# A change to a kernel

A Trainium2 kernel in raw Bass for eight cores. Each change is traced through the code before it is run; then its result is given, and at the end why.

## The inputs

From the reference program:

~~~python
kernel_name = 'mk_audio_tower_d4_tok_audfeat768_r4_a8b6ac'
~~~

The reference program's inputs, by name, type and shape, before any split over the cores:

~~~text
x: float32 [64, 64, 192]
L0_tok_w_down: float32 [192, 96]
L0_tok_b_down: float32 [96]
L0_tok_w_conv: float32 [96, 1, 4]
L0_tok_b_conv: float32 [96]
L0_tok_w_up: float32 [96, 192]
L0_tok_b_up: float32 [192]
L0_attn_in_proj_weight: float32 [576, 192]
L0_attn_in_proj_bias: float32 [576]
L0_attn_logit_scale: float32 [12, 1, 1]
L0_attn_head_scale: float32 [12, 1, 1]
L0_attn_out_w: float32 [192, 192]
L0_attn_out_b: float32 [192]
L0_ffn_gate_w: float32 [192, 8]
L0_ffn_gate_b: float32 [8]
L0_ffn_w1: float32 [8, 192, 768]
L0_ffn_b1: float32 [8, 768]
L0_ffn_w2: float32 [8, 768, 192]
L0_ffn_b2: float32 [8, 192]
L1_attn_qkv_w: float32 [576, 192]
L1_attn_qkv_b: float32 [576]
L1_attn_proj_w: float32 [192, 192]
L1_attn_proj_b: float32 [192]
L1_ffn_Wqk: float32 [192, 384]
L1_ffn_bqk: float32 [384]
L1_ffn_Wv: float32 [3, 192, 64]
L1_ffn_bv: float32 [3, 64]
L1_ffn_conv_w: float32 [64, 1, 3]
L1_ffn_conv_b: float32 [64]
L1_ffn_glob: float32 [4, 64]
L1_ffn_pos_bias: float32 [64, 64]
L1_ffn_Wg1: float32 [192, 32]
L1_ffn_bg1: float32 [32]
L1_ffn_Wg2: float32 [32, 3]
L1_ffn_bg2: float32 [3]
L1_ffn_Wp: float32 [192, 192]
L1_ffn_bp: float32 [192]
L2_attn_W_real: float32 [8, 192, 32]
L2_attn_W_imag: float32 [8, 192, 32]
L2_attn_pw1: float32 [8, 16, 192]
L2_attn_pb1: float32 [8, 16]
L2_attn_pw2: float32 [8, 16]
L2_attn_pb2: float32 [8]
L2_attn_m_real: float32 [8, 64, 32]
L2_attn_m_imag: float32 [8, 64, 32]
L2_attn_values: float32 [8, 64, 192]
L2_attn_gate_w: float32 [8, 1536]
L2_attn_gate_b: float32 [8]
L2_attn_out_w: float32 [192, 192]
L2_attn_out_b: float32 [192]
L2_attn_beta: float32 []
L2_attn_P_real: float32 [32, 32]
L2_attn_P_imag: float32 [32, 32]
L2_attn_C_real: float32 [32, 32]
L2_attn_C_imag: float32 [32, 32]
L2_attn_enc_r_w: float32 [32, 192]
L2_attn_enc_i_w: float32 [32, 192]
L2_attn_r_out_w: float32 [192, 64]
L2_attn_r_out_b: float32 [192]
L2_attn_ew1: float32 [3, 192, 192]
L2_attn_eb1: float32 [3, 192]
L2_attn_eg: float32 [3, 192]
L2_attn_ebt: float32 [3, 192]
L2_attn_ew2: float32 [3, 192, 192]
L2_attn_eb2: float32 [3, 192]
L2_attn_rw1: float32 [16, 192]
L2_attn_rb1: float32 [16]
L2_attn_rw2: float32 [3, 16]
L2_attn_rb2: float32 [3]
L2_ffn_router_w: float32 [8, 192]
L2_ffn_w1: float32 [8, 512, 192]
L2_ffn_w2: float32 [8, 192, 512]
L3_attn_w_qkv: float32 [576, 192]
L3_attn_w_proj: float32 [192, 192]
L3_attn_b_proj: float32 [192]
L3_ffn_router_w: float32 [5, 192]
L3_ffn_router_b: float32 [5]
L3_ffn_gate_w: float32 [5, 192, 256]
L3_ffn_up_w: float32 [5, 192, 256]
L3_ffn_down_w: float32 [5, 256, 192]
~~~

## The kernel

This version passes the check below. Parts that the changes do not touch are left out, as marked.

~~~python
from contextlib import ExitStack
import numpy as np
import concourse.bass as bass
from concourse import mybir
from concourse.alu_op_type import AluOpType as ALU
F32 = mybir.dt.float32
I32 = mybir.dt.int32
ACT = mybir.ActivationFunctionType
AX = mybir.AxisListType
P = 128
D = 192
C = 96
# ... lines 13 to 15 left out
T = TOK // P
CORES = 8
OWN = T // CORES
BANK = 512
# ... lines 20 to 29 left out
        self.sem = ctx.enter_context(nc.semaphore(name))
        self.primed, self.base = primed, 0
    def after(self, n):
        return self.base + self.primed + n
    def room(self, n):
        return self.base + n
    def passed(self, n):
        self.base += n
class Chain:
    def __init__(self, nc, ctx, name):
        self.sem = ctx.enter_context(nc.semaphore(name))
# ... lines 41 to 49 left out
class Core:
    def __init__(self, nc, ctx, dram):
# ... lines 52 to 54 left out
        self.T = T
        self.H = self.keep("residual", [P, T, D])
        self.ident = self.keep("identity", [P, P])
        self.ones = self.keep("ones", [P, P])
# ... lines 59 to 61 left out
        self.ps = ctx.enter_context(nc.psum_tensor("psum", [P, 8, BANK], F32))
# ... lines 63 to 77 left out
    def landing(self, name):
        if name not in self.landings:
            self.landings[name] = Count(self.nc, self.ctx, name)
        return self.landings[name]
# ... lines 82 to 86 left out
    def weights(self, mem, tag, names):
        self.w[tag] = {n: mem.enter_context(self.nc.sbuf_tensor(f"{tag}_{n}", list(self.dram[f"{tag}_{n}"].shape), F32)) for n in names}
        self.parts[tag] = self.landing(f"{tag}_weights_loaded")
# ... lines 90 to 95 left out
def norm_and_project(k, outs, loads, tag):
    nc, ps = k.nc, k.ps
    loaded = k.landing("constants_loaded")
    ones_ready, xn_ready, var_ready, std_ready = (k.count(n) for n in ("ones_ready", "xn_ready", "var_ready", "std_ready"))
    xn_transposed, xt_ready, projected = (k.count(n) for n in ("xn_transposed", "xt_ready", "projected"))
    with ExitStack() as mem:
        XN, XT = k.buffer(mem, "xn_tiles", [P, OWN, D]), k.buffer(mem, "xt_tiles", [P, OWN, NC, P])
        mv, rstd = k.mv[:, 0:OWN, :], k.rstd[:, 0:OWN]
        with nc.Block() as block:
# ... lines 105 to 110 left out
            def _(dve):
# ... lines 112 to 118 left out
                for t in range(OWN):
                    dve.tensor_scalar(XN[:, t, :], k.H[:, t, :], mv[:, t, 0:1], rstd[:, t:t + 1], ALU.subtract,
                                      ALU.mult).then_inc(xn_ready.sem, 1)
            @block.tensor
            def _(pe):
                for t in range(OWN):
                    pe.wait_ge(xn_ready.sem, xn_ready.after(t + 1))
                    for c in range(NC):
                        last = pe.transpose(ps[0:C, t, c * P:(c + 1) * P], XN[:, t, c * C:(c + 1) * C], k.ident[:, :])
# ... lines 128 to 153 left out
class Router:
    def __init__(self, k, L, E, kind, mem, lower=None, top=1, bank=0, own=None):
        self.own = own or k.T
        self.k, self.L, self.E, self.kind, self.lower, self.top, self.bank = k, L, E, kind, lower, top, bank
# ... lines 158 to 168 left out
    def vector(self, dve):
# ... lines 170 to 203 left out
        if kind == "balanced":
            dve.wait_ge(self.load_summed.sem, self.load_summed.after(1))
            dve.tensor_scalar(load_e[:, :], self.k.ps[:, self.bank, 0:E], -1.0, 1.0 - 0.9, ALU.add, ALU.mult).then_inc(self.load_used.sem, 1)
# ... lines 207 to 221 left out
    def tensor(self, pe):
        if self.kind == "balanced":
            pe.wait_ge(self.load_ready.sem, self.load_ready.after(1))
            pe.matmul(self.k.ps[:, self.bank, 0:self.E], self.k.ones[:, :], self.load_e[:, :], start=True,
# ... lines 226 to 232 left out
def experts(k, E, F, xt, w1, w2, W, func, router, tag, w1_up=None):
    nc, ps = k.nc, k.ps
    NF = F // P
    N = min(BANK, k.T * P)
# ... lines 237 to 243 left out
    per_chunk = 1 if w1_up is None else 2
    ring = 4 // per_chunk
    with ExitStack() as mem:
        hid = k.buffer(mem, "hidden", [P, 2, NF, N])
        gate = k.buffer(mem, "gate", [P, 2, N]) if w1_up is not None else None
        with nc.Block() as block:
            @block.tensor
            def _(pe):
                router.tensor(pe)
                for g in range(G):
                    def first(e):
                        for f in range(NF):
                            n = e * NF + f
                            pe.wait_ge(hidden_ready.sem, g * (E * NF) + (hidden_ready.base + hidden_ready.primed - ring + n + 1))
                            for m, w in enumerate((w1,) if w1_up is None else (w1, w1_up)):
# ... lines 259 to 262 left out
                    def second(e):
                        pe.wait_ge(hidden_ready.sem, g * (E * NF) + hidden_ready.after((e + 1) * NF))
                        for j in range(J):
                            if router.kind == "balanced" and e == 0 and 4 + j == router.bank:
# ... lines 267 to 279 left out
            def _(act):
                router.scalar(act)
                for g in range(G):
                    for e in range(E):
                        if w1_up is None:
                            act.wait_ge(expert_out.sem, g * (E * J) + expert_out.room((e + 1) * J))
                        for f in range(NF):
                            n = e * NF + f
                            act.wait_ge(hidden_in.sem, g * (E * NF) + hidden_in.after(n + 1))
                            if w1_up is None:
                                act.activation(hid[:, e % 2, f, :], ps[:, n % ring, 0:N], func).then_inc(hidden_ready.sem, 1)
                            else:
                                act.wait_ge(hidden_ready.sem, g * (E * NF) + (hidden_ready.base + hidden_ready.primed - 2 + n + 1))
                                act.activation(gate[:, n % 2, :], ps[:, (n % ring) * 2, 0:N], func).then_inc(gate_ready.sem, 1)
            @block.vector
            def _(dve):
                router.vector(dve)
                for g in range(G):
                    def up(e):
                        dve.wait_ge(expert_out.sem, g * (E * J) + expert_out.room((e + 1) * J))
                        for f in range(NF):
                            n = e * NF + f
                            dve.wait_ge(gate_ready.sem, g * (E * NF) + gate_ready.after(n + 1))
                            dve.tensor_tensor(hid[:, e % 2, f, :], gate[:, n % 2, :], ps[:, (n % ring) * 2 + 1, 0:N],
                                              ALU.mult).then_inc(hidden_ready.sem, 1)
                    def add(e):
                        for j in range(J):
                            t = g * J + j
                            h = k.H[:, bass.ds(t, 1), :]
                            dve.wait_ge(expert_added.sem, g * (E * J) + expert_added.room(e * J + j + 1))
                            dve.wait_ge(expert_out.sem, g * (E * J) + expert_out.after(e * J + j + 1))
                            dve.scalar_tensor_tensor(h, ps[:, 4 + j, 0:D], W[:, bass.ds(t, 1), e:e + 1], h, ALU.mult,
                                                     ALU.add).then_inc(expert_added.sem, 1)
                    if w1_up is not None:
                        up(0)
                    for e in range(E):
                        if w1_up is not None and e + 1 < E:
                            up(e + 1)
                        add(e)
    hidden_in.passed(G * E * NF)
    hidden_ready.passed(G * E * NF)
    expert_out.passed(G * E * J)
    expert_added.passed(G * E * J)
    if w1_up is not None:
        gate_ready.passed(G * E * NF)
def moe(k, tag, E, F, kind, top, func, gated=False, second=None, alongside=()):
    w = k.w[tag]
    with ExitStack() as mem:
        sb = lambda name, shape: mem.enter_context(k.nc.sbuf_tensor(f"{tag}_{name}", shape, F32))
        xt, W = sb("xt", [P, NC, OWN * P]), sb("weights", [P, k.T, E])
        route_tiles(k, tag, W[:, :, :], xt, alongside)
        chooser = Router(k, W[:, :, :], E, kind, mem, w["lower"], top, bank=7, own=OWN)
# ... lines 332 to 340 stand in the diff
    chooser = Router(k, W[:, :, :], FE, "argmax", mem, w["lower"], 1)
    k.weights(mem, "f0b", ("w2",))
    with nc.Block() as block:
        @block.sync
        def _(sp):
            k.fetch(sp, "f0b")
        @block.vector
        def _(dve):
            chooser.vector(dve)
        @block.scalar
        def _(act):
            chooser.scalar(act)
    chooser.finished()
    owner_no = mem.enter_context(nc.sbuf_tensor("f0_owner_no", [P, SLOTS], I32))
    slot_places(k, mem, W, *(w[n] for n in ("lower", "before", "floors", "slot_no")), k.token_row, owner_no)
    slot_experts(k, mem, XN, k.token_row, owner_no, w1, k.w["f0b"]["w2"])
def slot_places(k, mem, W, lower, before, floors, slot_no, pos, owner_no):
    nc, ps = k.nc, k.ps
    sb = lambda name, shape: mem.enter_context(nc.sbuf_tensor(f"f0_{name}", shape, F32))
    ranks_in = k.count("ranks_in")
    scan = [sb(f"scan{n}", [P, T, FE]) for n in range(2)]
    tot, rank = sb("tile_totals", [P, T, FE]), sb("rank", [P, T, FE])
    full = sb("tile_filled", [P, FE, T])
    slots, starts, ends = sb("slots_of", [P, FE]), sb("starts", [P, FE]), sb("ends", [P, FE])
    prior = sb("prior", [P, FE, FE])
    past, owner = sb("past", [P, SLOTS, FE]), sb("owner", [P, SLOTS])
    pos_f = sb("pos_f", [P, T])
    flat = W[:, :, :].rearrange("p t e -> p (t e)")
    with nc.Block() as block:
        @block.tensor
        def _(pe):
            pe.matmul(ps[:, 0, 0:T * FE], before[:, :], flat, start=True, stop=True)
            pe.matmul(ps[:, 1, 0:T * FE], k.ones[:, :], flat, start=True, stop=True).then_inc(ranks_in.sem, 1)
        @block.vector
        def _(dve):
            link = lambda ins: k.dve(dve, ins)
            k.dve.start()
            dve.wait_ge(ranks_in.sem, ranks_in.after(1))
            link(dve.tensor_copy(tot[:, :, :].rearrange("p t e -> p (t e)"), ps[:, 1, 0:T * FE]))
            now, step, n = tot, 1, 0
            while step < T:
                new = scan[n % 2]
                dve.tensor_copy(new[:, 0:step, :], now[:, 0:step, :])
                link(dve.tensor_tensor(new[:, step:T, :], now[:, step:T, :], now[:, 0:T - step, :], ALU.add))
                now, step, n = new, step * 2, n + 1
            counts = now[:, T - 1, :]
            link(dve.tensor_tensor(full[:, :, :], counts.unsqueeze(2).broadcast_to([P, FE, T]),
                                   floors[:, :].unsqueeze(1).broadcast_to([P, FE, T]), ALU.is_gt))
            link(dve.tensor_reduce(slots[:, :], full[:, :, :], AX.X, ALU.add))
            link(dve.tensor_tensor(prior[:, :, :], lower[:, :].rearrange("p (e j) -> p e j", e=FE),
                                   slots[:, :].unsqueeze(1).broadcast_to([P, FE, FE]), ALU.mult))
            link(dve.tensor_reduce(starts[:, :], prior[:, :, :], AX.X, ALU.add))
            link(dve.tensor_tensor(ends[:, :], starts[:, :], slots[:, :], ALU.add))
            link(dve.tensor_scalar(starts[:, :], starts[:, :], float(P), None, ALU.mult))
            link(dve.tensor_tensor(rank[:, :, :], now[:, :, :], tot[:, :, :], ALU.subtract))
            link(dve.tensor_tensor(rank[:, :, :], rank[:, :, :], ps[:, 0, 0:T * FE].rearrange("p (t e) -> p t e", e=FE), ALU.add))
            link(dve.tensor_tensor(rank[:, :, :], rank[:, :, :], starts[:, :].unsqueeze(1).broadcast_to([P, T, FE]), ALU.add))
            link(dve.tensor_tensor(rank[:, :, :], rank[:, :, :], W[:, :, :], ALU.mult))
            link(dve.tensor_reduce(pos_f[:, :], rank[:, :, :], AX.X, ALU.add))
            link(dve.tensor_copy(pos[:, :], pos_f[:, :]))
            link(dve.tensor_tensor(past[:, :, :], ends[:, :].unsqueeze(1).broadcast_to([P, SLOTS, FE]),
                                   slot_no[:, :].unsqueeze(2).broadcast_to([P, SLOTS, FE]), ALU.is_le))
            link(dve.tensor_reduce(owner[:, :], past[:, :, :], AX.X, ALU.add))
            link(dve.tensor_scalar(owner[:, :], owner[:, :], float(FE - 1), None, ALU.min))
            link(dve.tensor_copy(owner_no[:, :], owner[:, :]))
            k.dve.end()
    ranks_in.passed(1)
def slot_experts(k, mem, XN, pos, owner_no, w1, w2):
    nc, ps, dram = k.nc, k.ps, k.dram
    sb = lambda name, shape: mem.enter_context(nc.sbuf_tensor(f"f0_{name}", shape, F32))
    RING, YRING = 2, 4
    NF = FF // P
    HALF = NF // 2
    CHUNKS = [(0, 2), (2, 7), (7, 15), (15, SLOTS)]
    chunk_of = lambda s: sum(s >= end for _, end in CHUNKS)
    own1, own2 = sb("slot_w1", [P, RING, NC * FF]), sb("slot_w2", [P, RING, NF * D])
    XS, XT = sb("x_sorted", [P, SLOTS, D]), sb("xt_slot", [P, 2, NC, P])
    hid, Y = sb("hidden", [P, 2, NF * P]), sb("y", [P, YRING, D])
    w1s = own1[:, :, :].rearrange("p r (c f) -> p r c f", c=NC)
    w2s = own2[:, :, :].rearrange("p r (f d) -> p r f d", f=NF)
    scattered = k.landing("tokens_scattered")
    x_loaded = [k.landing(f"x_slots_loaded{n}") for n in range(len(CHUNKS))]
    ones_ready = k.count("ones_row_ready")
    w1_copied, w2_copied = k.count("slot_w1_copied"), k.count("slot_w2_copied")
    x_turned, xt_ready = k.count("x_slot_turned"), k.count("xt_slot_ready")
    hidden_in, gelu_ready = k.count("slot_hidden_in"), k.count("slot_gelu_ready")
    y_in, y_ready = k.count("slot_y_in"), k.count("slot_y_ready")
    y_stored = [k.landing(f"slot_y_stored{n}") for n in range(YRING)]
    with nc.Block() as block:
        @block.gpsimd
        def _(pool):
            for t in range(T):
                pool.indirect_dma_start(out=dram["routed_x"], out_offset=bass.IndirectOffsetOnAxis(ap=pos[:, t:t + 1], axis=0),
                                        in_=XN[:, t, :], in_offset=None).then_inc(scattered.sem, 16)
        @block.sync
        def _(sp):
            sp.wait_ge(scattered.sem, scattered.after(16 * T))
            rows = dram["routed_x"].rearrange("(s p) d -> p s d", p=P)
            for n, (a, b) in enumerate(CHUNKS):
                sp.dma_start(XS[:, a:b, :], rows[:, a:b, :]).then_inc(x_loaded[n].sem, 16)
            for s in range(SLOTS):
                sp.wait_ge(y_ready.sem, y_ready.after(s + 1))
                sp.dma_start(dram["routed_y"][s * P:(s + 1) * P, :], Y[:, s % YRING, :]).then_inc(y_stored[s % YRING].sem, 16)
            for n in range(YRING):
                sp.wait_ge(y_stored[n].sem, y_stored[n].after(16 * len(range(n, SLOTS, YRING))))
        @block.tensor
        def _(pe):
            def turn(s):
                n = chunk_of(s)
                pe.wait_ge(x_loaded[n].sem, x_loaded[n].after(16))
                if s >= 2:
                    pe.wait_ge(xt_ready.sem, xt_ready.after(s - 1))
                for c in range(NC):
                    last = pe.transpose(ps[0:C, s % 2, c * P:(c + 1) * P], XS[:, s, c * C:(c + 1) * C], k.ident[:, :])
                last.then_inc(x_turned.sem, 1)
            def first(s):
                pe.wait_ge(xt_ready.sem, xt_ready.after(s + 1))
                pe.wait_ge(w1_copied.sem, w1_copied.after(s + 1))
                if s == 0:
                    pe.wait_ge(ones_ready.sem, ones_ready.after(1))
                if s >= 2:
                    pe.wait_ge(gelu_ready.sem, gelu_ready.after(2 * (s - 1)))
                for f in range(NF):
                    for c in range(NC):
                        last = pe.matmul(ps[:, 2 + 2 * (s % 2) + f // HALF, f % HALF * P:(f % HALF + 1) * P],
                                         w1s[:, s % RING, c, f * P:(f + 1) * P], XT[:, s % 2, c, :], start=(c == 0), stop=(c == NC - 1))
                    if f % HALF == HALF - 1:
                        last.then_inc(hidden_in.sem, 1)
            def second(s):
                pe.wait_ge(w2_copied.sem, w2_copied.after(s + 1))
                if s >= 2:
                    pe.wait_ge(y_ready.sem, y_ready.after(s - 1))
                for f in range(NF):
                    if f % HALF == 0:
                        pe.wait_ge(gelu_ready.sem, gelu_ready.after(2 * s + f // HALF + 1))
# ... lines 476 to 481 stand in the diff
                    turn(s + 1)
                if s < SLOTS:
                    first(s)
                if s >= 1:
                    second(s - 1)
        @block.scalar
        def _(act):
            def spread(s):
                act.wait_ge(x_turned.sem, x_turned.after(s + 1))
                if s >= 2:
                    act.wait_ge(hidden_in.sem, hidden_in.after(2 * (s - 1)))
                act.copy(XT[0:C, s % 2, :, :], ps[0:C, s % 2, 0:NC * P]).then_inc(xt_ready.sem, 1)
            spread(0)
            for s in range(SLOTS):
                if s + 1 < SLOTS:
                    spread(s + 1)
                if s >= 2:
                    act.wait_ge(y_in.sem, y_in.after(s - 1))
                for h in range(2):
                    act.wait_ge(hidden_in.sem, hidden_in.after(2 * s + h + 1))
                    cols = slice(h * HALF * P, (h + 1) * HALF * P)
                    act.activation(hid[:, s % 2, cols], ps[:, 2 + 2 * (s % 2) + h, 0:HALF * P], ACT.Gelu).then_inc(gelu_ready.sem, 1)
        @block.vector
        def _(dve):
            expert = {}
            def copy_w1(s):
                expert[s] = dve.value_load(owner_no[0:1, s:s + 1], min_val=0, max_val=FE - 1)
                if s >= RING:
                    dve.wait_ge(hidden_in.sem, hidden_in.after(2 * (s - RING + 1)))
                dve.tensor_copy(own1[:, s % RING, :], w1[:, bass.ds(expert[s], 1), :]).then_inc(w1_copied.sem, 1)
            def copy_w2(s):
                if s >= RING:
                    dve.wait_ge(y_in.sem, y_in.after(s - RING + 1))
                dve.tensor_copy(own2[:, s % RING, :], w2[:, bass.ds(expert[s], 1), 0:NF * D]).then_inc(w2_copied.sem, 1)
            def add(s):
                if s >= YRING:
                    n = s % YRING
                    dve.wait_ge(y_stored[n].sem, y_stored[n].after(16 * (s // YRING)))
                dve.wait_ge(y_in.sem, y_in.after(s + 1))
                dve.tensor_tensor(Y[:, s % YRING, :], ps[:, 6 + s % 2, 0:D], w2[:, bass.ds(expert[s], 1), NF * D:(NF + 1) * D], ALU.add).then_inc(y_ready.sem, 1)
            dve.memset(XT[C:P, :, :, :], 1.0).then_inc(ones_ready.sem, 1)
            k.arrived(dve, "f0a")
            copy_w1(0)
            copy_w1(1)
            k.arrived(dve, "f0b")
            copy_w2(0)
            copy_w2(1)
            for s in range(SLOTS):
                if s + RING < SLOTS:
                    copy_w1(s + RING)
                add(s)
                if s + RING < SLOTS:
                    copy_w2(s + RING)
    scattered.passed(16 * T)
    for s in x_loaded:
        s.passed(16)
    for n, s in enumerate(y_stored):
        s.passed(16 * len(range(n, SLOTS, YRING)))
    ones_ready.passed(1)
    for s in (x_turned, xt_ready, y_in, y_ready, w1_copied, w2_copied):
        s.passed(SLOTS)
    for s in (hidden_in, gelu_ready):
        s.passed(2 * SLOTS)
def diagonal_blocks(ps, bank, NJ, L, eng_copy, dst_of, blocks):
    for b in blocks:
        rows = slice(b * L, (b + 1) * L)
        src = ps[rows, bank:bank + NJ, 0:3 * P].rearrange("p j (g m) -> p j g m", m=P)[:, :, :, b * L:(b + 1) * L]
        last = eng_copy(dst_of(rows).rearrange("p (j g) m -> p j g m", j=NJ), src)
    return last
def in_turns(k, depth, step, link=None):
    if link:
        link.start()
    for newest in range(k.T + depth - 1):
        tiles = [newest - n for n in range(depth)]
        step(*(n if 0 <= n < k.T else None for n in tiles))
    if link:
        link.end()
class Attention:
    G = 3
    def __init__(self, k, mem, tag, NJ, M, L, values, wo, bo, out_bank=0):
        self.k, self.NJ, self.M, self.L, self.values = k, NJ, M, L, values
        self.wo, self.bo, self.out_bank = wo, bo, out_bank
        sb = lambda name, shape: mem.enter_context(k.nc.sbuf_tensor(f"{tag}_{name}", shape, F32))
        S = self.S = NJ * self.G
        self.SC, self.PT, self.V = sb("scores", [P, 2, S, L]), sb("probs_t", [P, 2, S, P]), sb("values", [P, 2, S * M])
        self.OT, self.stat = sb("out_t", [NJ * M, 2, self.G, P]), sb("row_stat", [P, 2, S])
        self.exped, self.v_staged, self.out_ready = k.count("exped"), k.count("v_staged"), k.count("out_ready")
        self.probs_ready, self.pv_done = k.count("probs_ready", 2), k.count("pv_done", 2)
        self.ot_ready, self.out_added = k.count("ot_ready", 1), k.count("out_added", 1)
    def finished(self):
        for s in (self.exped, self.v_staged, self.probs_ready, self.pv_done, self.ot_ready, self.out_ready, self.out_added):
            s.passed(self.k.T)
    def zero(self, dve):
        self.k.dve.start()
        self.k.dve(dve, dve.memset(self.PT[:, :, :, :], 0.0))
        self.k.dve.end()
    def dve_probs(self, dve, t):
        k, L, sc, st = self.k, self.L, self.SC[:, t % 2, :, :], self.stat[:, t % 2, :]
        dve.wait_ge(self.exped.sem, self.exped.after(t + 1))
        k.dve(dve, dve.tensor_reduce(st, sc, AX.X, ALU.add))
        k.dve(dve, dve.reciprocal(st, st))
        k.dve(dve, dve.tensor_tensor(sc, sc, st.unsqueeze(2).broadcast_to([P, self.S, L]), ALU.mult))
# ... lines 584 to 605 left out
    def pe_project(self, pe, t):
# ... lines 607 to 610 left out
        pe.matmul(dst, k.ones[0:1, :], self.bo[0:1, :], start=True, stop=False)
# ... lines 612 to 653 left out
def note_stats(k, dve, tiles, last=None):
    if last is not None:
# ... lines 656 to 684 left out
class InverseRoots:
    def __init__(self, k, name):
        self.k = k
        self.stats_ready, self.var_ready, self.ready = k.landing(f"{name}_stats_ready"), k.landing(f"{name}_var_ready"), k.landing(f"{name}_rstd_ready")
# ... lines 689 to 707 left out
class CausalValues:
    def __init__(self, k, mem):
        self.k, self.w = k, k.w["f1"]
        sb = lambda name, shape: mem.enter_context(k.nc.sbuf_tensor(f"f1_{name}", shape, F32))
        self.XN, self.xt, self.VG = sb("xn", [P, 2, D]), sb("xt", [P, NC, TOK]), sb("vg", [P, T, D + 32])
        self.W, self.prod = sb("w", [P, T, 3]), sb("prod", [P, 4, 3, 32])
        self.norm = PowerNorm(k, "c")
        self.ones_ready, self.xn_ready = k.landing("ones_row_loaded"), k.count("c_xn_ready")
# ... lines 716 to 718 left out
    def ones(self, sp):
        sp.dma_start(self.xt[C:P, :, :], self.k.dram["ones_row"]).then_inc(self.ones_ready.sem, 16)
    def normalise(self, eng, t):
        if t >= 2:
            eng.wait_ge(self.x_turned.sem, self.x_turned.after(t - 1))
        self.norm.tile(eng, t, self.XN[:, t % 2, :]).then_inc(self.xn_ready.sem, 1)
    def turn(self, pe, t):
# ... lines 726 to 728 left out
        for c in range(NC):
            last = pe.transpose(self.k.ps[0:C, self.TURN_BANK, c * P:(c + 1) * P], self.XN[:, t % 2, c * C:(c + 1) * C], self.k.ident[:, :])
# ... lines 731 to 765 left out
class RoutedTiles:
    TURN_BANK, SCORE_BANK = 4, 6
    def __init__(self, k, mem, XN, W):
        self.k, self.XN, self.W, self.E = k, XN, W, W.shape[2]
# ... lines 770 to 773 left out
    def ones(self, dve):
        dve.memset(self.XR[C:P, :, :, :], 1.0).then_inc(self.ones_ready.sem, 1)
    def normalise(self, eng, t):
        self.norm.tile(eng, t, self.XN[:, t, :]).then_inc(self.xn_ready[t % 2].sem, 1)
    def turn(self, pe, t):
# ... lines 779 to 781 left out
        for c in range(NC):
            last = pe.transpose(self.k.ps[0:C, self.TURN_BANK + t % 2, c * P:(c + 1) * P], self.XN[:, t, c * C:(c + 1) * C], self.k.ident[:, :])
# ... lines 784 to 809 left out
def route_tiles(k, tag, W, xt, alongside=()):
    nc, ps = k.nc, k.ps
    E = W.shape[2]
# ... lines 813 to 816 left out
    with ExitStack() as mem:
# ... lines 818 to 821 left out
        with nc.Block() as block:
# ... lines 823 to 827 left out
            def _(pe):
                def turn(t):
# ... lines 830 to 832 left out
                    for c in range(NC):
                        last = pe.transpose(ps[0:C, t % 2, c * P:(c + 1) * P], normed(t)[:, c * C:(c + 1) * C], k.ident[:, :])
# ... lines 835 to 867 left out
def rotary_attention(k, then):
    nc, ps = k.nc, k.ps
    w = k.w["a1"]
    B = P // 32
    with ExitStack() as mem:
        sb = lambda name, shape: mem.enter_context(nc.sbuf_tensor(f"a1_{name}", shape, F32))
        XN, XT = sb("xn", [P, 2, D]), sb("xt", [P, 2, NC, P])
# ... lines 875 to 881 left out
        taken = [k.landing(f"rows_taken{n}") for n in range(RING_ROWS)]
        rows_added = k.count("a_rows_added")
        zeros_ready, fixed_ready = k.count("a_zeros_ready"), k.count("a_fixed_ready")
# ... lines 885 to 892 left out
        with nc.Block() as block:
            @block.sync
            def _(sp):
                then.ones(sp)
# ... lines 897 to 900 left out
            def _(pool):
                def take(t):
# ... lines 903 to 905 left out
                    pool.indirect_dma_start(out=k.taken[:, n, :], out_offset=None, in_=k.dram["routed_y"],
                                            in_offset=bass.IndirectOffsetOnAxis(ap=k.token_row[:, t:t + 1], axis=0)).then_inc(taken[n].sem, 16)
# ... lines 908 to 912 left out
                def normalise(t):
                    if t >= 2:
                        pool.wait_ge(x_turned.sem, x_turned.after(t - 1))
                    norm.tile(pool, t, XN[:, t % 2, :]).then_inc(xn_ready.sem, 1)
                def rotate(t):
                    pool.wait_ge(turned_in.sem, turned_in.after(t + 1))
                    if t == 0:
                        pool.wait_ge(zeros_ready.sem, zeros_ready.after(1))
# ... lines 921 to 933 left out
            def _(pe):
                def turn(t):
# ... lines 936 to 938 left out
                    for c in range(NC):
                        last = pe.transpose(ps[0:C, 0, c * P:(c + 1) * P], XN[:, t % 2, c * C:(c + 1) * C], k.ident[:, :])
# ... lines 941 to 950 left out
                def scores(t):
# ... lines 952 to 954 left out
                    for h in range(HEADS):
                        for b in range(B):
# ... lines 957 to 976 left out
                keep_busy(k, pe, 3, 12)
                k.arrived(pe, "a1")
                pe.wait_ge(zeros_ready.sem, zeros_ready.after(1))
# ... lines 980 to 983 left out
            def _(act):
# ... lines 985 to 1002 left out
                act.wait_ge(zeros_ready.sem, zeros_ready.after(1))
                act.wait_ge(fixed_ready.sem, fixed_ready.after(1))
                def place(t):
# ... lines 1006 to 1008 left out
                    for b in range(B):
# ... lines 1010 to 1015 left out
            def _(dve):
# ... lines 1017 to 1019 left out
                dve.memset(V[:, :, 0, 16:17], 1.0).then_inc(zeros_ready.sem, 1)
# ... lines 1021 to 1080 left out
        zeros_ready.passed(1)
# ... lines 1082 to 1085 left out
class MemoryFold:
    def __init__(self, k, mem):
# ... lines 1088 to 1092 left out
        self.squared, self.length_ready, self.slots_ready = k.landing("m_slots_squared"), k.landing("m_slot_length_ready"), k.landing("m_slots_ready")
        self.cleared, self.folded, self.turned, self.kept = k.landing("m_cleared"), k.landing("m_folded"), k.landing("m_slots_turned"), k.landing("m_fold_kept")
    VALUES_BANKS, SLOTS_BANKS = (2, 7), (0, 1)
    def square(self, act):
# ... lines 1097 to 1120 left out
    def fold(self, pe):
        k, ps, w = self.k, self.k.ps, self.k.w["a2"]
        k.arrived(pe, "a2")
        for n in range(4):
            bank = self.VALUES_BANKS[n // 2]
            for c in range(NC):
                pe.matmul(ps[:, bank, (n % 2) * D:(n % 2 + 1) * D], w["vt"][:, c, n, :], w["wout"][:, c, :], start=(c == 0), stop=(c == NC - 1))
# ... lines 1128 to 1132 left out
        for bank, name in zip(self.SLOTS_BANKS, ("m1", "m2")):
            for g in range(4):
                last = pe.transpose(ps[:, bank, g * P:(g + 1) * P], w[name][:, g, :, :].rearrange("p a d -> p (a d)"), k.ident[:, :])
        last.then_inc(self.turned.sem, 1)
    def keep(self, act):
        ps = self.k.ps
# ... lines 1139 to 1146 left out
        for n, bank in enumerate(self.SLOTS_BANKS):
            for j in range(2):
                rows = slice(64 * j, 64 * j + 64)
                src = ps[rows, bank, :].rearrange("p (g s) -> p g s", g=4)[:, :, rows]
# ... lines 1151 to 1157 left out
def causal_mixture(k, first, fold, roots):
    nc, ps = k.nc, k.ps
    w = k.w["f1"]
    E, HD, B = 3, 64, P // 32
    with ExitStack() as mem:
# ... lines 1163 to 1177 left out
        with nc.Block() as block:
# ... lines 1179 to 1228 left out
            def _(act):
# ... lines 1230 to 1244 left out
                fold.square(act)
# ... lines 1246 to 1248 left out
            def _(dve):
# ... lines 1250 to 1260 left out
                def shift(t):
# ... lines 1262 to 1265 left out
                    for b in range(B):
# ... lines 1267 to 1281 left out
                def turn_probs(t):
# ... lines 1283 to 1285 left out
                    for b in range(B):
# ... lines 1287 to 1315 left out
def transport_attention(k):
    nc = k.nc
    with ExitStack() as mem:
# ... lines 1319 to 1330 left out
        with nc.Block() as block:
            @block.tensor
            def _(pe):
                def step(new, old):
                    if old is not None:
                        a.pe_project(pe, old)
                    if new is not None:
# ... lines 1338 to 1340 left out
            def _(dve):
                a.zero(dve)
                def step(new, old):
                    if new is not None:
                        a.dve_probs(dve, new)
                    if old is not None:
# ... lines 1347 to 1349 left out
            def _(act):
                def step(new, old):
                    if new is not None:
                        act.wait_ge(a.probs_ready.sem, a.probs_ready.room(new + 1))
                        act.activation(a.SC[:, new % 2, :, :], Z[:, new, :, :], ACT.Exp, scale=0.25).then_inc(a.exped.sem, 1)
                    if old is not None:
# ... lines 1356 to 1362 left out
def transport_kernel(k, mem, Q, K, off):
    nc, ps = k.nc, k.ps
# ... lines 1365 to 1377 left out
    with nc.Block() as block:
        @block.scalar
        def _(act):
# ... lines 1381 to 1383 left out
            def step(new, old):
                if old is not None:
# ... lines 1386 to 1388 left out
                if new is not None:
# ... lines 1390 to 1397 left out
        def _(dve):
# ... lines 1399 to 1406 left out
            def step(new, old):
                if new is not None:
# ... lines 1409 to 1414 left out
                if old is not None:
# ... lines 1416 to 1424 left out
        def _(pe):
            def step(new, old):
                if old is not None:
# ... lines 1428 to 1430 left out
                if new is not None:
# ... lines 1432 to 1434 left out
                    for g in range(3):
                        last = pe.transpose(ps[:, p, g * P:(g + 1) * P], QN[:, p, g * P:(g + 1) * P], k.ident[:, :])
# ... lines 1437 to 1445 left out
    nc, ps = k.nc, k.ps
# ... lines 1447 to 1523 left out
def cosine_attention(k, xt, XF, WF):
    nc, ps = k.nc, k.ps
    w = k.w["a0"]
    L, VT, RAW = 64, 12, 8
    with ExitStack() as mem:
# ... lines 1529 to 1535 left out
        limit_ready, scale_ready, zeros_ready, fixed_ready = k.count("s_limit_ready"), k.count("s_scale_ready"), k.count("s_zeros_ready"), k.count("s_fixed_ready")
# ... lines 1537 to 1545 left out
        with nc.Block() as block:
            @block.gpsimd
            def _(pool):
                pool.memset(QN[:, :, :, :], 0.0)
                pool.memset(V[:, :, :, :, 16:HP], 0.0).then_inc(zeros_ready.sem, 1)
                pool.wait_ge(zeros_ready.sem, zeros_ready.after(1))
                pool.memset(V[0:L, :, :, 0, 16:17], 1.0).then_inc(zeros_ready.sem, 1)
                pool.wait_ge(zeros_ready.sem, zeros_ready.after(2))
# ... lines 1554 to 1565 left out
            def _(pe):
# ... lines 1567 to 1579 left out
                def turn_qn(t):
# ... lines 1581 to 1585 left out
                    for m in range(2):
                        for g in range(3):
                            src = QN[:, t % 2, HEADS * m + 4 * g:HEADS * m + 4 * g + 4, :].rearrange("p h d -> p (h d)")
                            last = pe.transpose(ps[:, 2 + m, g * P:(g + 1) * P], src, k.ident[:, :])
# ... lines 1590 to 1601 left out
                def turn_probs(t):
# ... lines 1603 to 1606 left out
                    for m in range(2):
                        for g in range(3):
                            src = SC[:, t % 3, 6 * m + 2 * g:6 * m + 2 * g + 2, :].rearrange("p h n -> p (h n)")
                            last = pe.transpose(ps[:, 2 + m, g * P:(g + 1) * P], src, k.ident[:, :])
# ... lines 1611 to 1664 left out
            def _(dve):
# ... lines 1666 to 1707 left out
                dve.wait_ge(zeros_ready.sem, zeros_ready.after(2))
# ... lines 1709 to 1715 left out
        zeros_ready.passed(2)
# ... lines 1717 to 1725 left out
        with nc.Block() as block:
# ... lines 1727 to 1739 left out
            def _(dve):
# ... lines 1741 to 1749 left out
                then.ones(dve)
# ... lines 1751 to 1764 left out
def temporal_tokens(k, xt):
    nc, ps = k.nc, k.ps
    FR, B, N = 16, 4, 64
    SPAN = FR * B * N
    H, L = FR // 2, 64
    FRAMES = P * L // TOK
    with ExitStack() as mem:
# ... lines 1772 to 1775 left out
        hd, y, sg = sb("down_out", [C, SPAN]), sb("y", [C, B, H, N]), sb("sigmoid", [C, B, H, N])
        z, zt, XN = sb("z", [P, T, C]), sb("z_t", [C, 2, P]), sb("xn", [P, 4, D])
        scratch = k.dram["scratch"]
        down_loaded, conv_loaded, up_loaded = k.landing("tok_down_loaded"), k.landing("tok_conv_loaded"), k.landing("tok_up_loaded")
        x_loaded = [k.landing(f"x_part_loaded{n}") for n in range(B)]
        z_stored, z_loaded = k.landing("z_stored"), [k.landing(f"z_part_loaded{n}") for n in range(4)]
        cleared, zeros_ready = k.landing("routed_rows_cleared"), k.count("zeros_ready")
        down_in, down_kept = k.count("down_in"), k.count("down_kept")
        conv_ready, sigmoid_ready, z_ready = k.count("conv_ready"), k.count("sigmoid_ready"), k.count("z_ready")
# ... lines 1785 to 1787 left out
        NB = SPAN // BANK // B
        with nc.Block() as block:
            @block.sync
            def _(sp):
                q = SPAN // B
                sp.dma_start(wd[:, :, :], k.dram["tok_down"]).then_inc(down_loaded.sem, 16)
                for n in range(B):
# ... lines 1795 to 1797 left out
                for dst, name in ((k.ident[:, :], "identity"), (wu[:, :], "tok_up"), (bu[:, :], "tok_up_bias")):
                    sp.dma_start(dst, k.dram[name]).then_inc(up_loaded.sem, 16)
                sp.wait_ge(zeros_ready.sem, zeros_ready.after(1))
                sp.dma_start(k.dram["routed_x"].rearrange("(s p) d -> p s d", p=P),
                             zeros[:, :].unsqueeze(1).broadcast_to([P, SLOTS, D])).then_inc(cleared.sem, 16)
                for s in k.all_primed:
                    sp.sem_inc(s.sem, s.primed)
                for n in range(B):
                    sp.wait_ge(z_ready.sem, z_ready.after(n + 1))
                    sp.dma_start(scratch.rearrange("(p b n) -> p b n", p=C, b=B)[:, n, :],
                                 sg[:, n, :, :].rearrange("p f n -> p (f n)")).then_inc(z_stored.sem, 16)
                sp.wait_ge(z_stored.sem, z_stored.after(16 * B))
                for n in range(4):
                    sp.dma_start(z[:, 4 * n:4 * n + 4, :], scratch.rearrange("(t p f) -> p t f", p=P, f=C)[:, 4 * n:4 * n + 4, :]).then_inc(z_loaded[n].sem, 16)
                k.fetch(sp, "a0")
                sp.wait_ge(cleared.sem, cleared.after(16))
                for n in range(4):
                    sp.wait_ge(z_loaded[n].sem, z_loaded[n].after(16))
            @block.gpsimd
            def _(pool):
                def normalise(t):
                    if t >= 4:
                        pool.wait_ge(x_turned.sem, x_turned.after(t - 3))
                    norm.tile(pool, t, XN[:, t % 4, :]).then_inc(xn_ready.sem, 1)
                pool.memset(k.half[:, :], -0.5)
                pool.memset(zeros[:, :], 0.0).then_inc(zeros_ready.sem, 1)
                pool.wait_ge(zeros_ready.sem, zeros_ready.after(1))
                pool.memset(k.ones[:, :], 1.0).then_inc(zeros_ready.sem, 1)
                pool.wait_ge(zeros_ready.sem, zeros_ready.after(2))
                pool.memset(xt[C:P, :, :], 1.0).then_inc(zeros_ready.sem, 1)
                pool.wait_ge(zeros_ready.sem, zeros_ready.after(3))
                in_stages(k, (0, normalise))
            @block.tensor
            def _(pe):
                def turn(t):
                    if t % 4 == 0:
                        pe.wait_ge(z_loaded[t // 4].sem, z_loaded[t // 4].after(16))
                    if t >= 2:
                        pe.wait_ge(zt_ready.sem, zt_ready.after(t - 1))
                    pe.transpose(ps[0:C, t % 2, 0:P], z[:, t, :], k.ident[:, :]).then_inc(z_turned.sem, 1)
                def up(t):
                    pe.wait_ge(zt_ready.sem, zt_ready.after(t + 1))
                    if t >= 2:
                        pe.wait_ge(added.sem, added.after(t - 1))
                    pe.matmul(ps[:, 2 + t % 2, 0:D], zt[:, t % 2, :], wu[:, :], start=True, stop=True).then_inc(up_in.sem, 1)
                def turn_x(t):
                    pe.wait_ge(xn_ready.sem, xn_ready.after(t + 1))
                    if t >= 2:
                        pe.wait_ge(xt_ready.sem, xt_ready.after(t - 1))
# ... lines 1847 to 1852 stand in the diff
                        pe.wait_ge(x_loaded[b // NB].sem, x_loaded[b // NB].after(16))
                    if b >= 4:
                        pe.wait_ge(down_kept.sem, down_kept.after(b - 3))
                    for c in range(NC):
                        r = C + 1 - c
                        last = pe.matmul(ps[0:C, b % 4, :], wd[0:r, c, :], xf[0:r, c, b * BANK:(b + 1) * BANK], start=(c == 0), stop=(c == NC - 1))
# ... lines 1859 to 1864 stand in the diff
                def gate(n):
                    act.wait_ge(conv_ready.sem, conv_ready.after(n + 1))
                    act.activation(sg[:, n, :, :], y[:, n, :, :], ACT.Sigmoid, scale=1.702).then_inc(sigmoid_ready.sem, 1)
                for b in range(B * NB):
                    act.wait_ge(down_in.sem, down_in.after(b + 1))
                    act.copy(hd[:, b * BANK:(b + 1) * BANK], ps[0:C, b % 4, :]).then_inc(down_kept.sem, 1)
                    if b % NB == NB - 1 and b > NB:
                        gate(b // NB - 1)
                gate(B - 1)
                def spread_z(t):
                    act.wait_ge(z_turned.sem, z_turned.after(t + 1))
                    if t >= 2:
                        act.wait_ge(up_in.sem, up_in.after(t - 1))
                    act.copy(zt[:, t % 2, :], ps[0:C, t % 2, 0:P]).then_inc(zt_ready.sem, 1)
                def spread_x(t):
                    act.wait_ge(x_turned.sem, x_turned.after(t + 1))
                    for c in range(NC):
                        dst = xt[0:C, c, :].rearrange("p (n l) -> p l n", l=L)[:, FRAMES * t:FRAMES * (t + 1), :]
                        last = act.copy(dst, ps[0:C, 4 + t % 2, c * P:(c + 1) * P].rearrange("p (l n) -> p l n", l=FRAMES))
                    last.then_inc(xt_ready.sem, 1)
                in_stages(k, (0, spread_z), (2, by_fours(lambda g: norm.root(act, g))), (7, spread_x))
            @block.vector
            def _(dve):
                link = lambda ins: k.dve(dve, ins)
                def convolve(n):
                    dve.wait_ge(down_kept.sem, down_kept.after(NB * n + NB))
                    x = hd[:, n * FR * N:(n + 1) * FR * N].rearrange("p (n t) -> p t n", t=FR)
                    out = lambda a, b: y[:, n, a:b, :]
                    link(dve.tensor_scalar(out(0, H), x[:, 0:FR:2, :], conv[:, 1:2], conv[:, 4:5], ALU.mult, ALU.add))
                    link(dve.scalar_tensor_tensor(out(0, H), x[:, 1:FR:2, :], conv[:, 2:3], out(0, H), ALU.mult, ALU.add))
                    link(dve.scalar_tensor_tensor(out(1, H), x[:, 1:FR - 2:2, :], conv[:, 0:1], out(1, H), ALU.mult, ALU.add))
                    dve.scalar_tensor_tensor(out(0, H - 1), x[:, 2:FR:2, :], conv[:, 3:4], out(0, H - 1), ALU.mult, ALU.add).then_inc(conv_ready.sem, 1)
                def multiply(n):
                    dve.wait_ge(sigmoid_ready.sem, sigmoid_ready.after(n + 1))
                    s = sg[:, n, :, :]
                    dve.tensor_tensor(s, s, y[:, n, :, :], ALU.mult).then_inc(z_ready.sem, 1)
                def add(t):
                    dve.wait_ge(up_in.sem, up_in.after(t + 1))
                    dve.tensor_tensor(k.H[:, t, :], ps[:, 2 + t % 2, 0:D], bu[:, :], ALU.add).then_inc(added.sem, 1)
                    dve.wait_ge(added.sem, added.after(t + 1))
                    last = note_stats(k, dve, [t])
                    if t % 4 == 3:
                        k.dve(dve, last)
                        norm.variance(dve, t // 4)
                dve.wait_ge(conv_loaded.sem, conv_loaded.after(16))
                k.dve.start()
                for n in range(B):
# ... lines 1912 to 1914 left out
                multiply(B - 1)
# ... lines 1916 to 1922 left out
        z_stored.passed(16 * B)
        zeros_ready.passed(3)
        for s in (conv_ready, sigmoid_ready, z_ready):
            s.passed(B)
        for s in (down_in, down_kept):
            s.passed(B * NB)
# ... lines 1929 to 1945 left out
def memory_read(k, mem, H1, p_tok, fold, roots):
    nc, ps = k.nc, k.ps
# ... lines 1948 to 1975 left out
    with nc.Block() as block:
# ... lines 1977 to 1997 left out
        def _(pe):
            def turn(t):
# ... lines 2000 to 2002 left out
                for c in range(NC):
                    last = pe.transpose(ps[0:C, 0, c * P:(c + 1) * P], H1[:, t, c * C:(c + 1) * C], k.ident[:, :])
# ... lines 2005 to 2035 left out
            def turn(t, bank, src, turned):
                for c in range(4):
                    last = pe.transpose(ps[:, bank, c * P:(c + 1) * P], flat(src)[:, c * P:(c + 1) * P], k.ident[:, :])
# ... lines 2039 to 2067 left out
        def _(act):
# ... lines 2069 to 2083 left out
            def square(t):
# ... lines 2085 to 2105 left out
            in_stages(k, (0, parts), (3, spread_attn), (1, square), (3, exps), (4, spread_gated))
# ... lines 2107 to 2178 left out
def reasoning(k, mem, H1, H2, p_tok):
    nc, ps = k.nc, k.ps
# ... lines 2181 to 2193 left out
    ab_ready, folded, z_ready = k.count("r_ab_ready"), k.count("r_folded"), k.count("r_z_ready")
# ... lines 2195 to 2206 left out
    with nc.Block() as block:
        @block.tensor
        def _(pe):
            def turn(t):
                if t >= 1:
                    pe.wait_ge(ht_ready.sem, ht_ready.after(t))
                for c in range(NC):
                    last = pe.transpose(ps[0:C, 0, c * P:(c + 1) * P], H1[:, t, c * C:(c + 1) * C], k.ident[:, :])
                last.then_inc(h_turned.sem, 1)
            def couple(t):
# ... lines 2217 to 2222 left out
                if t == 0:
                    pe.wait_ge(z_ready.sem, z_ready.after(1))
# ... lines 2225 to 2229 left out
            def turn_feats(g):
# ... lines 2231 to 2233 left out
                for t in range(NT):
                    last = pe.transpose(ps[0:K + 1, 6, t * P:(t + 1) * P], F[:, NT * g + t, :], k.ident[:, :])
# ... lines 2236 to 2254 left out
        def _(act):
# ... lines 2256 to 2275 left out
            act.copy(ENC[0:C, :, K:3 * K], ps[0:C, 6, 0:2 * P]).then_inc(z_ready.sem, 1)
# ... lines 2277 to 2374 left out
    for s in (sigmoid_ready, norm2_ready, norm_ready, ab_ready, folded, z_ready, qe_ready, q_in, rest_ready):
# ... lines 2376 to 2382 left out
def routed_experts(k, mem, H2):
    nc, ps = k.nc, k.ps
# ... lines 2385 to 2401 left out
    with nc.Block() as block:
        @block.tensor
        def _(pe):
            def turn(t):
                if t >= 1:
                    pe.wait_ge(ht_ready.sem, ht_ready.after(t))
                for c in range(NC):
                    last = pe.transpose(ps[0:C, 0, c * P:(c + 1) * P], H2[:, t, c * C:(c + 1) * C], k.ident[:, :])
                last.then_inc(h_turned.sem, 1)
            def first(t):
# ... lines 2412 to 2415 left out
                for bank, cols in ((b, slice(0, cut)), (b + 1, slice(cut, W1 + NR))):
                    for c in range(NC):
                        last = pe.matmul(ps[:, bank, 0:cols.stop - cols.start], HT[:, t % 2, c, :], w["w1"][:, c, cols],
                                         start=(c == 0), stop=(c == NC - 1))
                last.then_inc(x_in.sem, 1)
            def turn_weighed(t):
# ... lines 2422 to 2425 left out
                for c in range(2 * KE):
                    pe.transpose(ps[0:C, b + c // 4, (c % 4) * P:(c % 4 + 1) * P], G[:, t % 2, c * C:(c + 1) * C], k.ident[:, :])
                pe.transpose(ps[0:KE, b + 1, 3 * P:4 * P], rg[:, t, :], k.ident[:, :]).then_inc(turned.sem, 1)
# ... lines 2429 to 2573 left out
def finish(k, out):
    stored = k.landing("output_stored")
# ... lines 2576 to 2580 left out
def build(nc, dram, out):
    with ExitStack() as ctx:
# ... lines 2583 to 2586 left out
        k.token_row, k.taken = ctx.enter_context(nc.sbuf_tensor("token_row", [P, T], I32)), k.keep("taken_rows", [P, RING_ROWS, D])
        with ExitStack() as routed:
            XF, WF = (routed.enter_context(nc.sbuf_tensor(f"f0_{n}", [P, T, width], F32)) for n, width in (("xn", D), ("chosen", FE)))
            k.weights(routed, "f0a", ("w1",))
            with ExitStack() as mem:
                k.weights(mem, "a0", ("w", "wo", "log_scale", "head_scale"))
                xt = mem.enter_context(nc.sbuf_tensor("a0_xt", [P, NC, TOK], F32))
# ... lines 2594 to 2623 left out
def by_chunk(w, bias=None, height=P):
# ... lines 2625 to 2627 left out
    if bias is not None:
# ... lines 2629 to 2637 left out
def expert_rows(w):
    E, F, _ = w.shape
    return w.reshape(E, F // P, P, D).transpose(2, 0, 1, 3)
def expert_chunks(w, bias=None):
    return np.stack([by_chunk(w[e], None if bias is None else bias[e]) for e in range(w.shape[0])], 1)
def head_rows(w, bias=None):
    n = w.shape[1]
    a = pad_heads(w.T).T.reshape(3, P, n).transpose(1, 0, 2)
    if bias is not None:
        a[16, 0] = bias
    return a
def layouts(i):
    a = {"identity": np.eye(P, dtype=np.float32), "ones_row": np.ones((P - C, NC, TOK), np.float32)}
    for tag, E in (("f0", 8), ("f1", 3), ("f2", 8), ("f3", 5)):
        a[f"{tag}_lower"] = rows(np.tril(np.ones((E, E), np.float32), -1).reshape(E * E))
# ... lines 2653 to 2659 left out
    a["f0_before"] = np.triu(np.ones((P, P), np.float32), 1)
# ... lines 2661 to 2763 left out
~~~

## The check

Each version is built for the chip and then run in the instruction-level simulator with its race detector on. The run must end, and the outputs must be finite and agree with the reference within bounds. A version can fail by a data race, a semaphore race, a deadlock, NaN or inf, wrong values, a read of memory that it has not written, or a refusal by the build. The simulator fills memory that was never written with NaN and refuses most reads of bytes that still belong to an earlier tile.

## Change 1, to the kernel above

~~~diff
--- before.py
+++ after.py
@@ -332,9 +332,10 @@
         k.T = OWN
         experts(k, E, F, xt, w["w1"], k.w[second or tag]["w2"], W, func, chooser, second or tag, w1_up=w["up"] if gated else None)
         chooser.finished()
-def keep_busy(k, pe, bank, times):
+def keep_busy(k, pe, bank, times, square=None):
+    square = k.ident if square is None else square
     for _ in range(times):
-        pe.matmul(k.ps[:, bank, :], k.ident[:, :], k.ident[:, :].unsqueeze(1).broadcast_to([P, BANK // P, P]), start=True, stop=True)
+        pe.matmul(k.ps[:, bank, :], square[:, :], square[:, :].unsqueeze(1).broadcast_to([P, BANK // P, P]), start=True, stop=True)
 def routed_moe(k, mem, XN, W, w1):
     nc = k.nc
     w = k.w["f0"]
@@ -476,6 +477,8 @@
                     last = pe.matmul(ps[:, 6 + s % 2, 0:D], hid[:, s % 2, f * P:(f + 1) * P], w2s[:, s % RING, f, :],
                                      start=(f == 0), stop=(f == NF - 1))
                 last.then_inc(y_in.sem, 1)
+            pe.wait_ge(scattered.sem, scattered.after(16 * (T - 4)))
+            keep_busy(k, pe, 7, 7)
             turn(0)
             for s in range(SLOTS + 1):
                 if s + 1 < SLOTS:
@@ -1847,6 +1850,8 @@
                     for c in range(NC):
                         last = pe.transpose(ps[0:C, 4 + t % 2, c * P:(c + 1) * P], XN[:, t % 4, c * C:(c + 1) * C], k.ident[:, :])
                     last.then_inc(x_turned.sem, 1)
+                pe.wait_ge(zeros_ready.sem, zeros_ready.after(2))
+                keep_busy(k, pe, 7, 8, k.ones)
                 pe.wait_ge(down_loaded.sem, down_loaded.after(16))
                 for b in range(B * NB):
                     if b % NB == 0:
@@ -1859,6 +1864,8 @@
                     last.then_inc(down_in.sem, 1)
                 pe.wait_ge(down_kept.sem, down_kept.after(B * NB))
                 pe.wait_ge(up_loaded.sem, up_loaded.after(48))
+                pe.wait_ge(z_ready.sem, z_ready.after(B))
+                keep_busy(k, pe, 7, 5)
                 in_stages(k, (0, turn), (1, up), (7, turn_x))
             @block.scalar
             def _(act):
~~~

### Trace

1. Hunks in order.
 - `keep_busy` gains `square`, defaulting to `k.ident`. Stationary and moving operands both come from it.
 - `slot_experts`, tensor: a wait on `scattered` at `after(16 * (T - 4))`, then 7 matmuls into bank 7 from `k.ident`, before `turn(0)`.
 - `temporal_tokens`, tensor, early: a wait on `zeros_ready` at 2, then 8 matmuls into bank 7 from `k.ones`.
 - `temporal_tokens`, tensor, later: a wait on `z_ready` at B, then 5 matmuls into bank 7 from `k.ident`.

2. Operands of `keep_busy`. `ident` and `ones` are both `keep(..., [P, P])`. The broadcast gives [128, 4, 128], which is 512 columns, and fp32 makes that one 2 KiB bank. `start=True, stop=True` makes each matmul its own group. The older call `keep_busy(k, pe, 3, 12)` still takes the default. Legal and unchanged for old callers.

3. Early block in `temporal_tokens`. Who writes `k.ones` first? Pool runs `memset(zeros)` with increment 1, waits for 1, runs `memset(k.ones[:, :], 1.0)` with increment 2, waits for 2, then `memset(xt)` with increment 3. Each increment is held behind the previous one, so value 2 can only mean that `ones` has landed. Pool does not wait on PE before these memsets, so no cycle forms. `after(2)` agrees with `zeros_ready.passed(3)` at the end.

4. Bank 7 in that block. The printed uses are `b % 4` (banks 0 to 3), `t % 2` (0, 1), `2 + t % 2` (2, 3) and `4 + t % 2` (4, 5). No printed reader or writer touches 7 on another engine. The spare results are never read. The bank question closes on those index expressions.

5. Later block. Is `ident` there? `pe.wait_ge(up_loaded.sem, up_loaded.after(48))` precedes, and three DMAs of 16 make exactly 48, the full total. Could the wait on `z_ready` stop everything? With B = 4, `multiply(n)` increments it, needing `sigmoid_ready`, which needs `conv_ready`, which needs `down_kept`. PE has already passed `down_kept.after(B * NB)`, so all its convolution inputs are issued and kept. ACT's `gate(B - 1)` comes before `spread_z`, and DVE's `multiply(B - 1)` has no printed dependence on later PE work. The wait is met at the total, 4, and adds no cycle visible in the printed lines.

6. `slot_experts`, bank 7. `second(s)` writes `ps[:, 6 + s % 2, 0:D]`, so bank 7 is first used for s = 1, later in PE order. DVE's `add(1)` reads it after `y_in.after(2)`. MATMULs complete in program order on TensorE according to the Trainium skill's TensorE page, so the spare matmuls end before that increment. `second(1)` has `start=(f == 0)`, which overwrites the spare values. No data fault.

7. `slot_experts`, the wait itself. Pool issues T transfers:
 `for t in range(T): pool.indirect_dma_start(...).then_inc(scattered.sem, 16)`.
 No wait stands between them. The `z` loads cover 4 × 4 tiles, so T is 16: total 256, new threshold 16 × 12 = 192. Which increments reach 192? Each transfer posts sixteen +1 writes from engines that finish independently. For example, transfers 0 to 10 complete (176) with 8 engines each of 11 and 12 give 192; so do twelve complete transfers, or any twelve of the sixteen. The Trainium skill's DMA page says transfers in flight sharing one semaphore can fill each other's count, and that an intermediate value does not tell which bytes have landed. The threshold can therefore be met by different sets of increments.

8. Does anything else order those increments? The existing consumer is `sp.wait_ge(scattered.sem, scattered.after(16 * T))`, at 256, which only the full set can reach. The other printed waits on shared DMA counts also take a total: 48 on `up_loaded`, `16 * B` on `z_stored`. Where partial progress matters the code uses one semaphore each: `x_loaded[n]`, `z_loaded[n]`, `y_stored[n]`. The new wait is the only printed one at a partial count over unordered DMA increments. A single issuing queue does not order completions. Nothing closes this.

9. Does it matter that the wait guards only dummy work? Values do not change: `turn(0)` still waits on `x_loaded[0]`, which follows the full wait on SP. No deadlock either, as 192 is below 256. A semaphore check does not depend on use of the data, so harmless values do not clear it.

10. Weighing. The added matmuls, operands, banks and the two waits in `temporal_tokens` hold. The one fault is the partial wait on `scattered` at 192 of 256, with four or more transfers possibly still in flight. The forecast is a semaphore race there. The remaining doubt is whether the detector treats one Pool queue's increments as ordered.

Verdict before the run: it fails with a semaphore race (chance of passing: 17 in 100).

### Result

The version failed with a semaphore race.

~~~text
SemaphoreRace: PE (I-3180) waits for semaphore $164 tokens_scattered >= 192, which can be met by Pool (I-3074) (incremented it to 16), Pool (I-3077) (incremented it to 32), Pool (I-3080) (incremented it to 48), Pool (I-3083) (incremented it to 64), Pool (I-3086) (incremented it to 80), Pool (I-3089) (incremented it to 96), Pool (I-3092) (incremented it to 112), Pool (I-3095) (incremented it to 128), Pool (I-3098) (incremented it to 144), Pool (I-3101) (incremented it to 160), Pool (I-3104) (incremented it to 176), Pool (I-3107) (incremented it to 192) and also by Pool (I-3086) (incremented it to 80), Pool (I-3089) (incremented it to 96), Pool (I-3092) (incremented it to 112), Pool (I-3095) (incremented it to 128), Pool (I-3098) (incremented it to 144), Pool (I-3101) (incremented it to 160), Pool (I-3104) (incremented it to 176), Pool (I-3107) (incremented it to 192), Pool (I-3110) (incre
~~~

## Trying a fix

Step 7 found this fault: I-3180 is PE's new wait at 192, and the sets starting at I-3074 and I-3086 are its interchangeable transfers; the message is cut after I-3110. The first T - 4 scatters need their own semaphore, awaited in full, which keeps the early start.

~~~diff
--- before.py
+++ after.py
@@ -420,5 +420,5 @@
     w1s = own1[:, :, :].rearrange("p r (c f) -> p r c f", c=NC)
     w2s = own2[:, :, :].rearrange("p r (f d) -> p r f d", f=NF)
-    scattered = k.landing("tokens_scattered")
+    scattered, scattered_first = k.landing("tokens_scattered"), k.landing("first_tokens_scattered")
     x_loaded = [k.landing(f"x_slots_loaded{n}") for n in range(len(CHUNKS))]
     ones_ready = k.count("ones_row_ready")
@@ -433,8 +433,9 @@
             for t in range(T):
                 pool.indirect_dma_start(out=dram["routed_x"], out_offset=bass.IndirectOffsetOnAxis(ap=pos[:, t:t + 1], axis=0),
-                                        in_=XN[:, t, :], in_offset=None).then_inc(scattered.sem, 16)
+                                        in_=XN[:, t, :], in_offset=None).then_inc((scattered_first if t < T - 4 else scattered).sem, 16)
         @block.sync
         def _(sp):
-            sp.wait_ge(scattered.sem, scattered.after(16 * T))
+            sp.wait_ge(scattered_first.sem, scattered_first.after(16 * (T - 4)))
+            sp.wait_ge(scattered.sem, scattered.after(16 * 4))
             rows = dram["routed_x"].rearrange("(s p) d -> p s d", p=P)
             for n, (a, b) in enumerate(CHUNKS):
@@ -478,5 +479,5 @@
                                      start=(f == 0), stop=(f == NF - 1))
                 last.then_inc(y_in.sem, 1)
-            pe.wait_ge(scattered.sem, scattered.after(16 * (T - 4)))
+            pe.wait_ge(scattered_first.sem, scattered_first.after(16 * (T - 4)))
             keep_busy(k, pe, 7, 7)
             turn(0)
@@ -536,5 +537,6 @@
                 if s + RING < SLOTS:
                     copy_w2(s + RING)
-    scattered.passed(16 * T)
+    scattered_first.passed(16 * (T - 4))
+    scattered.passed(16 * 4)
     for s in x_loaded:
         s.passed(16)
~~~

PE's 192 is now the whole total of its semaphore, so only all twelve first scatters can meet it. SP waits for that 192 and for the other 64, so every row lands before the loads, and both bases advance by their totals. The new risk is one more semaphore, with the allocation partly unprinted. The other added waits stand on ordered or total counts, so a hidden second fault seems unlikely. Chance of passing: 88 in 100.

The patched version passed the check.

The run bears out the cause: with the first twelve scatters on a semaphore awaited in full, the race is gone. The patched version was not run on a chip. The patch cures the fault and keeps PE's early start and all three groups of spare matmuls. Of the change's own lines only PE's wait before `turn(0)` differs, which now names `scattered_first`; the cost is one more semaphore. The waits on `zeros_ready` and `z_ready` passed along with it, though no run tested either hunk alone.

## Why change 1 failed

The message reports the deciding fact: PE's wait at 192 can be met by different sets of increments that nothing orders. An increment that a `>=` wait does not count is safe when it is ordered after the wait, or after the increments that the wait counts; the last four scatters are ordered after neither. The Trainium skill's DMA page agrees that DMAs in flight on one semaphore can fill each other's count. Before the change, SP's wait at `16 * T` was the only printed wait on `scattered`, and only all sixteen scatters can meet it.

On a chip (not run) only the start time of the spare matmuls would vary. Their results in bank 7 are overwritten by `start=(f == 0)` before `add(1)` reads. `turn(0)` still waits for `x_loaded[0]`, which SP issues after the full 256. Only the checker objects.

The trace in hindsight. Step 7 decided it, and its mixed count holds: 176 + 8 + 8 = 192.

Step 8 is false where it lists `y_stored[n]` under "one semaphore each" and says the other waits on shared DMA counts "also take a total". Each `y_stored[n]` carries several stores, and `add(s)` waits on it at `16 * (s // YRING)`, below the total. That wait is safe because store s follows `y_ready` from `add(s)`, which has already waited for the slot's earlier stores.

Step 5 rests partly on left-out lines in the vector block. The patched version keeps the `z_ready` wait and ran to the end, so that wait does not deadlock there. The first result settles step 10's doubt: the checker does not take one Pool queue's DMA increments as ordered.

To carry over. When a change adds a wait below the full count on a semaphore raised by several DMAs in flight, check whether a different subset of them can reach that count. None can where each uncounted increment is ordered after the wait or after the counted increments, as with `y_stored[n]`. If one can, it is a semaphore race here even when the wait guards only dummy work.
